# A change to a kernel

A Trainium2 kernel in Tile. Each change is traced through the code before it is run; then its result is given, and at the end why.

## The inputs

From the reference program:

~~~python
kernel_name = 'mk_gnn_preln_d1_gnn_r8_ca77dd'
_drawn_inputs = setup_inputs
def setup_inputs(seed: int=0):
    np.random.seed(seed)
    _w = jnp.asarray
    def _rec_inputs():
        import jax
        import jax.numpy as jnp
        _gk = jax.random.key(seed)
        x = -0.000202 + 1 * jax.random.normal(jax.random.fold_in(_gk, 1), (6250, 128), jnp.float32)
        src = jax.random.randint(jax.random.fold_in(_gk, 2), (200000,), 0, 6250, jnp.int32)
        dst = jnp.minimum((6250 * jax.random.uniform(jax.random.fold_in(_gk, 3), (200000,)) ** 2.0).astype(jnp.int32), 49999)
        _o = jnp.argsort(dst, stable=True)
        src = src[_o]
        dst = dst[_o]
        edge_attr_20 = jax.random.uniform(jax.random.fold_in(_gk, 11), (200000, 20), jnp.float32, 0.0, 1)
        edge_weight1 = jax.random.uniform(jax.random.fold_in(_gk, 13), (200000, 1), jnp.float32, 0.0, 1)
        return (x, src, dst, edge_attr_20, edge_weight1)
    x, src, dst, edge_attr_20, edge_weight1 = _rec_inputs()
    def _L0_gnn_setup():
        import jax, jax.numpy as jnp
        import numpy as np
        N_ATOMS = 6250
        N_PAIRS = 200000
        F = 128
        NF = 128
        RBF = 20
        LOG2 = float(np.log(2.0))
        def shifted_softplus(x):
            return jax.nn.softplus(x) - LOG2
        key = jax.random.key(seed)
        ks = jax.random.split(key, 12)
        inv = lambda n: 1.0 / np.sqrt(n)
        return {'atomic_embedding': jax.random.normal(ks[0], (N_ATOMS, F), jnp.float32), 'pair_indices': jax.random.randint(ks[1], (2, N_PAIRS), 0, N_ATOMS, jnp.int32), 'f_ij': jax.random.uniform(ks[2], (N_PAIRS, RBF), jnp.float32), 'f_ij_cutoff': jax.random.uniform(ks[3], (N_PAIRS, 1), jnp.float32), 'W_in': jax.random.normal(ks[4], (F, NF), jnp.float32) * inv(F), 'W_f1': jax.random.normal(ks[5], (RBF, NF), jnp.float32) * inv(RBF), 'b_f1': jnp.zeros((NF,), jnp.float32), 'W_f2': jax.random.normal(ks[6], (NF, NF), jnp.float32) * inv(NF), 'b_f2': jnp.zeros((NF,), jnp.float32), 'W_o1': jax.random.normal(ks[7], (NF, F), jnp.float32) * inv(NF), 'b_o1': jnp.zeros((F,), jnp.float32), 'W_o2': jax.random.normal(ks[8], (F, F), jnp.float32) * inv(F), 'b_o2': jnp.zeros((F,), jnp.float32)}
    _L0_gnn_all = _L0_gnn_setup()
    _L0_gnn_in = {k: v for k, v in _L0_gnn_all.items() if k in ('W_in', 'W_f1', 'b_f1', 'W_f2', 'b_f2', 'W_o1', 'b_o1', 'W_o2', 'b_o2')}
    del _L0_gnn_all
    return {'x': x, 'src': src, 'dst': dst, 'edge_attr_20': edge_attr_20, 'edge_weight1': edge_weight1, 'L0_gnn_W_in': _L0_gnn_in['W_in'], 'L0_gnn_W_f1': _L0_gnn_in['W_f1'], 'L0_gnn_b_f1': _L0_gnn_in['b_f1'], 'L0_gnn_W_f2': _L0_gnn_in['W_f2'], 'L0_gnn_b_f2': _L0_gnn_in['b_f2'], 'L0_gnn_W_o1': _L0_gnn_in['W_o1'], 'L0_gnn_b_o1': _L0_gnn_in['b_o1'], 'L0_gnn_W_o2': _L0_gnn_in['W_o2'], 'L0_gnn_b_o2': _L0_gnn_in['b_o2']}
def setup_inputs(seed=0):
    import zlib
    import numpy as np
    out = dict(_drawn_inputs(seed))
    spreads = {'L0_gnn_b_f1': (0.0, 0.1),
     'L0_gnn_b_f2': (0.0, 0.1),
     'L0_gnn_b_o1': (0.0, 0.1),
     'L0_gnn_b_o2': (0.0, 0.1)}
    factors = {}
    for name, (base, spread) in spreads.items():
        noise = np.random.default_rng([zlib.crc32(name.encode()), seed]).standard_normal(out[name].shape)
        drawn = base * np.exp(spread * noise) if base else spread * noise
        out[name] = jnp.asarray(drawn.astype(out[name].dtype))
    for name, factor in factors.items():
        out[name] = (out[name] * factor).astype(out[name].dtype)
    return out
~~~

## The kernel

This version passes the check below. Parts that the changes do not touch are left out, as marked.

~~~python
from contextlib import ExitStack
import concourse.bass as bass
import concourse.tile as tile
from concourse import mybir
from concourse._compat import with_exitstack
F32 = mybir.dt.float32
BF16 = mybir.dt.bfloat16
I32 = mybir.dt.int32
I16 = mybir.dt.int16
F16 = mybir.dt.float16
AF = mybir.ActivationFunctionType
ALU = mybir.AluOpType
AX = mybir.AxisListType
PSUM = bass.MemoryType.PSUM
DRAM = bass.MemoryType.DRAM
SP = mybir.EngineType.SP
EPS = 1e-5
P = 128
SC = 1024
SEG = 512
GRP = 16
CAP = 32
# ... lines 23 to 37 stand in the diff
    "over_pe": (1, "PE1"), "over_out": (1, "PE1"), "over_idx": (5, "DM"), "over_dg": (6, "L"), "over_row": (6, "PE2"),
    "over_eq": (1, "D0"), "over_sum": (8, "PE2"), "over_copy": (1, "A0"), "over_ji": (2, "DM"), "over_int": (3, "AX"),
    "so0": (-4, "D2"), "so1": (-2, "D2"), "so2": (-1, "DR"), "evac": (1, "DM"), "unit": (0, "PE2"), "rk_group": (-6, "DR"),
    "rk_local": (-2, "D2"), "rk_count": (-5, "PE2"), "rk_own": (-4, "D0"), "rk_over": (-2, "PE2"), "rk_slot": (-1, "D1"),
    "stat": (-1, "DR"), "rs0": (0, "AX"), "norm": (0, "D2"), "tp": (1, "PE2"), "relu": (2, "AE"), "mm": (2, "PE1"),
    "x1": (3, "L"), "rm": (3, "D0"), "x2": (3, "A2"), "x3": (4, "DR"), "fmax": (-4, "D2"), "f1": (0, "A1"),
    "f2": (0, "D2"), "f3": (1, "A2"), "f4": (1, "D2"), "l_eq": (1, "DM"), "l_count": (2, "PE2"), "l_dup": (1, "D0"),
    "l_scan": (1, "D1"), "l_before": (1, "PE2"), "l_index": (1, "D0"), "l_id": (2, "DR"), "l_place": (4, "PE2"),
    "l_take": (1, "D0"), "l_dg": (0, "AE"), "l_same": (1, "D0"), "l_sum": (1, "PE2"), "l_copy": (1, "L"),
    "l_ji": (1, "DM"), "l_int": (4, "L"),
}
UCLASS = 0
LSHIFT = 0
MAGIC = 12582912.0
BIG = 1024
SW = 16
LEARLY = 12
# ... lines 55 to 60 stand in the diff
PREP_GAP = 9
TAIL_AHEAD = 5
WIN = 21
WSEG = 256
HB = 64
NR = 3 * WIN
NACC = 4
FPARTS = ((0, 3), (3, 2), (5, 1))
CQ = 16
EARLY_N = 256
ZMAX = 60.0
HALF_AT = 64
@with_exitstack
def tile_gnn(ctx: ExitStack, tc: tile.TileContext, x, fB, cT, srcT, srcr, srci, dstr, win_, wf1, wf2, bias, bo1c, wo1,
             wo2, consts, ident, cmap, out, n_edges):
    nc = tc.nc
    N = out.shape[0]
    NP = x.shape[0]
    NB, RB, BE = fB.shape
    EP = NB * BE
    KF = 6 * RB
    K1 = KF + 3
    FE = RB * BE // P
    NSC = EP // SC
    HALF = NSC // 2
    spread = big(NSC)
    NCH = -(-n_edges // P)
    NQ = -(-NCH // 4)
    NPT = NP // P
    groups = node_groups(NP)
    tgroups = [(g * 512, min(4, (NP - g * 512) // P)) for g in range(-(-NP // 512))]
    NG = len(groups)
    caps = base_caps(NP, NSC)
    ACC_R = NP + P
    GN = NP // GRP
    ZR = 10 if ACC_R % 10 == 0 else 1
    ZEARLY = 3
    K1_END, K2_END, K3_END = 0, 16, 100
    Z2, Z3 = range(ZR), range(14, 14 + 3 * ZR, 3)
    mpq = sorted_quads(NQ)
    mpi = {q: n for n, q in enumerate(mpq)}
    ulist = unit_list(mpq)
    units = {u[0] for u in ulist}
    mbufs = [max(len(qs) + sum(q > qs[-1] and q + 4 <= i for q in mpq) for i, s, n, qs in ulist if s // 2 == j)
             for j in range(2)]
    splain = [q for q in range(NQ) if q not in mpi]
    plain = {q: n for n, q in enumerate(splain)}
    NS = len(splain)
    SR = -(-NS // 2)
    LB, LE = listed(NS) if spread else (0, 0)
    CE = min(128, EP // P) if spread else EP // P
    CB = min(4 * NS + 64, EP // P) if spread else 0
    lend = splain[LE - 1] if LE else 0
    scat = [0] * (NQ + 60)
    for q in splain:
        scat[q + (2 if LB <= plain[q] < LE else 4)] += min(4, NCH - 4 * q)
    NW = -(-(LE - LB) // SW)
    LR = P * NW
    ZL = ACC_R // ZR // P
    wsize = [min(SW, LE - LB - SW * w) for w in range(NW)]
    wend = [splain[LB + SW * w + wsize[w] - 1] for w in range(NW)]
    wlag = [LLAG] * (NW - 1) + [LASTLAG]
    for w in range(NW):
        scat[wend[w] + wlag[w] + 4] += 1
    for q in mpq[1::2] + mpq[-1:] * (len(mpq) % 2):
        scat[q + 10] += 1
    RET = max(120, sum(scat) - 64)
    ret_at = min(i for i in range(len(scat)) if sum(scat[:i + 1]) >= RET)
    cp = ctx.enter_context(tc.tile_pool(name="cp", bufs=1))
    dp = ctx.enter_context(tc.tile_pool(name="dp", bufs=1, space=DRAM))
    pg = ctx.enter_context(tc.tile_pool(name="pg", bufs=2))
    edge = ctx.enter_context(ExitStack())
    ld = edge.enter_context(tc.tile_pool(name="ld", bufs=3))
    wk = edge.enter_context(tc.tile_pool(name="wk", bufs=2))
    sp_ = edge.enter_context(tc.tile_pool(name="sp", bufs=4))
    ps = edge.enter_context(tc.tile_pool(name="ps", bufs=2, space=PSUM))
    accs = []
    for k in range(NACC):
        a_ = dp.tile([ACC_R + LR, P], F32, name=f"acc{k}")
        accs.append(a_)
    tab = dp.tile([NP * 3, P], BF16, name="tab")
# ... lines 142 to 162 left out
    accT = cp.tile([P, NP], F32, name="accT")
    zero = cp.tile([P, ACC_R // ZR], F32, name="zero")
    wgtb = cp.tile([P, 1], BF16, name="wgtb")
    iotw = cp.tile([P, GN // 2 + SLOTS], F16, name="iot")
    iot = iotw[:, GN // 2:]
# ... lines 168 to 246 left out
        hps = ps.tile([P, 4, P], F32, tag="B", name="hps", bufs=4)
# ... lines 248 to 257 left out
        xps = ps.tile([P, 4, P], F32, tag="B", name="xps", bufs=4)
# ... lines 259 to 284 left out
        del pst[g]
    def fb_load(b):
        t_ = ld.tile([P, FE], F32, tag="fb", name="fb", bufs=2)
        nc.sync.dma_start(t_, fB[b].rearrange("r e -> (r e)").rearrange("(p e) -> p e", p=P))
        fst[b] = {"f": t_}
    def fb_1(b):
        f3 = wk.tile([P, 3, FE], BF16, tag="f3", name="f3", bufs=2)
        nc.scalar.copy(f3[:, 0], fst[b]["f"])
        fst[b]["f3"] = f3
    def fb_max(b):
        nc.vector.tensor_reduce(fmax[:, b:b + 1], fst[b]["f"] if b in fst else late["fb"], axis=AX.X, op=ALU.max, apply_absolute_value=True)
    def fb_2(b):
        fr = wk.tile([P, FE], F32, tag="fr", name="fr", bufs=1)
        nc.vector.tensor_tensor(fr, fst[b]["f"], fst[b]["f3"][:, 0], op=ALU.subtract)
        fst[b]["fr"] = fr
    def fb_3(b):
        nc.scalar.copy(fst[b]["f3"][:, 1], fst[b]["fr"])
    def fb_4(b):
        f3 = fst[b]["f3"]
        nc.vector.tensor_tensor(f3[:, 2], fst[b]["fr"], f3[:, 1], op=ALU.subtract)
        nc.sync.dma_start(fsd[b].rearrange("g (p e) -> p g e", p=P), f3)
        late["fb"] = fst.pop(b)["f"]
    def seg_of(s):
        return SEG if spread and s < HALF else WSEG
    def load_sc(s):
        pp, hh, nh = s % HALF, s // HALF, min(SC, NQ * SEG - s * SC) // SEG
        top = caps[s]
        u = s % 2
        if u == 0:
            late["rb"] = ld.tile([P, 2, SEG], BF16, tag="rb", name="rb", bufs=2)
        rb, ft = late["rb"], fts[s // 2 % len(fts)]
        if s < 2 or u == 0:
            c = 1 if s < 2 else 2
            n = min(c * SC, NQ * SEG - s * SC)
            b, o = s * SC // BE, s * SC % BE
            for g, m in FPARTS:
                nc.sync.dma_start(ft[g * RB:(g + m) * RB, u * SC:u * SC + n],
                                  fsd[b, :m].rearrange("g (r e) -> (g r) e", r=RB)[:, o:o + n])
            for j in range(2):
                nc.sync.dma_start(rb[j * HB:(j + 1) * HB, u:u + c], reld[s:s + c, j * SEG:(j + 1) * SEG].unsqueeze(0)
                                  .to_broadcast([HB, c, SEG]))
        wn = ld.tile([P, 2, P], BF16, tag="wn", name="wn")
        m = SEG // seg_of(s)
        _, regs = nc.values_load_multi_w_load_instructions(
            base_3[pp:pp + 1, hh, 0:m * nh], engines=[SP], min_val=0, max_val=3 * top,
            skip_runtime_bounds_check_because="three times a place clamped on the chip to [0, top]")
        for k in range(m * nh):
            j, c = divmod(k, m)
            nc.sync.dma_start(wn[j * HB:j * HB + NR, c, :], tab[bass.ds(regs[k], NR), :])
        loads[s] = (ft[:, u * SC:(u + 1) * SC], rb[:, u], wn)
    def s1_pe(q):
        ft = loads[q // 2][0]
        j = q % 2
        z = ps.tile([P, 512], F32, tag="A", name="z", bufs=4)
        nc.tensor.matmul(z, ws, ft[:K1, j * SEG:(j + 1) * SEG], start=True, stop=True)
        st.setdefault(q, {})["z"] = z
    def s1_exp(q):
        a = wk.tile([P, 512], F32, tag="e", name="a", bufs=3)
        nc.scalar.activation(a, st[q]["z"], AF.Exp)
        st[q]["a"] = a
    def s1_ln(q):
        a = st[q]["a"]
        nc.scalar.activation(a, a, AF.Ln, bias=half, scale=0.5)
    def s1_oh(q):
        if q % 2 == 0:
            rb = loads[q // 2][1]
            oh = wk.tile([P, 512], BF16, tag="oh", name="oh")
            v = slice(0, min(2, NQ - q) * HB)
            nc.vector.tensor_scalar(oh[v], rb[v], rowid[v], None, op0=ALU.is_equal)
            late["oh"] = oh
        st[q]["oh"] = late["oh"]
    sbs = {}
    def sb_load(k):
        n = min(2, NS - 2 * k) * SEG
        t_ = ld.tile([P, 2 * SEG], I16, tag="sb", name="sb", bufs=4)
        nc.sync.dma_start(t_[:, :n], src16[k:k + 1, :n].to_broadcast([P, n]))
        sbs[k] = t_
    def plainq(q):
        return q not in mpi and not LB <= plain[q] < LE
    def s1_eq(q):
# ... lines 365 to 372 stand in the diff
        for b in range(2):
            nc.vector.tensor_tensor(eq[:, 2 * b:2 * b + 2],
                                    v[:, 2 * b * P:2 * (b + 1) * P].rearrange("p (i t) -> p t i", t=2),
                                    srcT_sb[:, n * 4 + 2 * b:n * 4 + 2 * b + 2].unsqueeze(2).to_broadcast([P, 2, P]),
                                    op=ALU.is_equal)
        st[q]["eq"] = eq
    lst = {}
    def l_base(w):
        return ACC_R + P * (NW - 1 - w)
    def l_eq(k):
        n = 2 * k
        eq = wk.tile([P, 4, P, 2], BF16, tag="eql", name="eql", bufs=2)
        nc.vector.tensor_tensor(eq, sbs.pop(k).rearrange("p (b i t) -> p b i t", b=4, t=2),
                                srcT_sb[:, n * 4:n * 4 + 8].rearrange("p (b t) -> p b t", t=2).unsqueeze(2)
                                .to_broadcast([P, 4, P, 2]), op=ALU.is_equal)
        lst["eq", k] = eq
    def l_count(g):
        t = ps.tile([P, 512], F32, tag="B", name="lcnt", bufs=4)
        for k in range(2):
            eq = lst.pop(("eq", 2 * g + k))
            for c in range(8):
                nc.tensor.matmul(t[:, 8 * k + c:8 * k + c + 1], eq[:, c // 2, :, c % 2], wgtb, start=True, stop=True)
        lst["cnt", g] = t
    def l_dup(w, g):
        if g == 0:
            lst["dup", w] = sp_.tile([P, 4 * SW], F32, tag="ldup", name="ldup", bufs=2)
        gg = (LB + SW * w) // 4 + g
        nc.vector.tensor_scalar(lst["dup", w][:, 16 * g:16 * g + 16], lst.pop(("cnt", gg))[:, :16], wgt2, None,
                                op0=ALU.is_ge)
    def l_scan(w):
        n = 4 * wsize[w]
        dup = lst["dup", w][:, :n]
        j = sp_.tile([P, 4 * SW], F32, tag="lj", name="lj", bufs=1)[:, :n]
        nc.vector.tensor_tensor_scan(j, dup, dup, 0.0, op0=ALU.add, op1=ALU.max)
        jd = sp_.tile([P, 4 * SW], BF16, tag="ljd", name="ljd", bufs=1)[:, :n]
        nc.vector.tensor_tensor(jd, j, dup, op=ALU.mult)
        tot = sp_.tile([P, 1], BF16, tag="ltot", name="ltot", bufs=1)
        nc.vector.tensor_copy(tot, j[:, n - 1:])
        lst["j", w], lst["jd", w], lst["tot", w] = j, jd, tot
    def l_before(w):
        t = ps.tile([P, 512], F32, tag="B", name="lpre", bufs=4)
        nc.tensor.matmul(t[:, 0:1], tri, lst.pop(("tot", w)), start=True, stop=True)
        lst["pre", w] = t
    def l_index(w):
        n0 = 4 * (LB + SW * w)
        n = 4 * wsize[w]
        dup, j, pre = lst.pop(("dup", w))[:, :n], lst.pop(("j", w)), lst.pop(("pre", w))[:, 0:1]
        row = sp_.tile([P, 4 * SW], F32, tag="lrow", name="lrow", bufs=1)[:, :n]
        nc.vector.tensor_scalar(row, j, pre, None, op0=ALU.add)
        oh = sp_.tile([P, P + LCAP + 1], BF16, tag="loh", name="loh", bufs=1)
        nc.vector.tensor_scalar(oh[:, :P + LCAP], iotl, pre, None, op0=ALU.is_equal)
        bad = sp_.tile([P, 4 * SW], F32, tag="lbad", name="lbad", bufs=1)[:, :n]
        nc.vector.tensor_scalar(bad, row, float(P), None, op0=ALU.is_gt)
        nc.vector.scalar_tensor_tensor(bad, j, float(LCAP), bad, op0=ALU.is_gt, op1=ALU.max)
        nc.vector.tensor_scalar(row, row, float(l_base(w) - 1), None, op0=ALU.add)
        nc.vector.scalar_tensor_tensor(j, row, trash, bad, op0=ALU.subtract, op1=ALU.mult)
        nc.vector.tensor_tensor(row, row, j, op=ALU.subtract)
        nc.vector.tensor_tensor(row, row, dup, op=ALU.mult)
        ji = sp_.tile([P, 4 * SW], I32, tag="lji", name="lji", bufs=2)[:, :n]
        nc.vector.tensor_tensor(ji, row, srcT_sb[:, n0:n0 + n], op=ALU.max)
        nc.vector.tensor_tensor(dropT[:, n0:n0 + n], bad, dup, op=ALU.mult)
        lst["ji", w], lst["oh", w] = ji, oh
    def l_id(w):
        n0 = 4 * (LB + SW * w)
        jd = lst.pop(("jd", w))
        own = sp_.tile([P, LCAP], F32, tag="lown", name="lown", bufs=1)
        n = 4 * wsize[w]
        t = wk.tile([P, 4 * SW], BF16, tag="lsel", name="lsel", bufs=1)[:, :n]
        for k in range(LCAP):
            nc.vector.scalar_tensor_tensor(t, jd, float(k + 1), srcT_sb[:, n0:n0 + n], op0=ALU.is_equal,
                                           op1=ALU.mult, accum_out=own[:, k:k + 1])
        two = sp_.tile([P, LCAP, 2], BF16, tag="ltwo", name="ltwo", bufs=1)
        nc.vector.tensor_copy(two[:, :, 0], own)
        nc.vector.tensor_tensor(two[:, :, 1], own, two[:, :, 0], op=ALU.subtract)
        lst["two", w] = two
    def l_place(w):
        t = ps.tile([P, 512], F32, tag="B", name="lid", bufs=4)
        oh, two = lst.pop(("oh", w)), lst.pop(("two", w))
        for k in range(LCAP):
            o = LCAP - 1 - k
# ... lines 453 to 468 left out
    def l_same(j):
        eq = wk.tile([P, P], F32, tag="leq", name="leq", bufs=1)
        nc.vector.tensor_scalar(eq, mp["L", j].pop("row")[:, :P], idl[:, j:j + 1], None, op0=ALU.is_equal)
        mp["L", j]["eq"] = eq
    def l_sum(j):
        t = ps.tile([P, 512], F32, tag="B", name="lsum", bufs=4)
        for k in range(NACC):
            nc.tensor.matmul(t[:, :P], mp["L", j]["eq"], lst["m", j][:, k], start=(k == 0), stop=(k == NACC - 1))
        nc.tensor.matmul(t[:, P:P + 1], mp["L", j]["eq"], wgt, start=True, stop=True)
# ... lines 478 to 512 left out
    def s2_m(q):
        if q in mpi:
# ... lines 515 to 521 left out
    def s3_pe(q):
# ... lines 523 to 526 left out
        for h in range(2):
            pp = ps.tile([P, 2, 256], F32, tag="B", name="pp", bufs=4)
            for c in range(2):
                k = 2 * h + c
                nc.tensor.matmul(pp[:, c, :129], st[q]["eq"][:, k, :], m[:, k, :129], start=True, stop=True)
# ... lines 532 to 578 left out
    def rank_group(r):
        qs = mpq[RKQ * r:RKQ * r + RKQ]
        nc4 = 4 * len(qs)
        srcf = wk.tile([P, 4 * RKQ], F32, tag="srcf", name="srcf", bufs=1)
        o = 4 * (NS + RKQ * r)
        nc.vector.tensor_scalar(srcf[:, :nc4], srcT_sb[:, o:o + nc4], float(GN // 2), None, op0=ALU.subtract)
        srcf = srcf[:, :nc4]
        cnt = wk.tile([P, 4 * RKQ], F32, tag="cnt", name="cnt", bufs=1)[:, :nc4]
        nc.vector.tensor_scalar(cnt, srcf, 1.0 / GN, 0.5 / GN, op0=ALU.mult, op1=ALU.add)
# ... lines 588 to 592 left out
        rk[r] = {"G": G[:, :nc4], "n": nc4, "qs": qs, "srcf": srcf, "cnt": cnt}
    def rank_local(r):
        nc4 = rk[r]["n"]
        ext = exts[r % 2]
        nc.vector.scalar_tensor_tensor(ext[:, :nc4, 1], rk[r]["cnt"], float(-GN), rk[r]["srcf"], op0=ALU.mult,
# ... lines 598 to 617 left out
        t = ps.tile([P, 512], F32, tag="B", name="rkp", bufs=4)
# ... lines 619 to 623 left out
        nc.vector.tensor_reduce(rank, rk[r]["ps"][:, :n * GRP].rearrange("p (x g) -> p x g", g=GRP), axis=AX.X,
                                op=ALU.max)
# ... lines 626 to 629 left out
        t = ps.tile([P, 512], F32, tag="B", name="rko", bufs=4)
# ... lines 631 to 649 left out
    def perm_oh(q):
        r, j = divmod(mpi[q], RKQ)
# ... lines 652 to 667 left out
    def part_ext(q):
        r, j = divmod(mpi[q], RKQ)
# ... lines 670 to 672 left out
        t = ps.tile([P, 512], F32, tag="B", name="pq", bufs=4)
# ... lines 674 to 677 left out
    def perm_out(q, k):
        h, s = divmod(k, 2)
        if s == 0:
            mp[q]["sg", h] = wk.tile([P, 2, MW], BF16, tag="eq", name="sg", bufs=3)
# ... lines 682 to 689 left out
    def over_pe(q):
        qs = mpq[mpi[q] // 2 * 2:mpi[q] + 1]
        t = ps.tile([P, 512], F32, tag="B", name="po", bufs=4)
        for p in qs:
            for c in range(4):
                nc.tensor.matmul(t[:, :PW], mp[p]["pm"][:, c, GRP * BCAP:], high(mp[p]["pt"][:, c:c + 1, :PW])[:, 0],
                                 start=(p == qs[0] and c == 0), stop=(p == q and c == 3))
        mp[q]["po"] = t
    def over_out(q):
        nc.scalar.copy(mos[mpi[q] // 2 % 2][:, :PW], mp[q].pop("po")[:, :PW])
    def over_idx(q):
        mo = mos[mpi[q] // 2 % 2]
        so = sp_.tile([P, 1], F32, tag="ovs", name="ovs", bufs=5)
        nc.vector.scalar_tensor_tensor(so, mo[:, PW - 1:PW], float(GN), mo[:, PW - 2:PW - 1], op0=ALU.mult, op1=ALU.add)
# ... lines 704 to 708 left out
    def over_row(q):
        t = ps.tile([P, 512], F32, tag="B", name="orow", bufs=4)
        if q in mpi:
            mo = mos[mpi[q] // 2 % 2]
# ... lines 713 to 718 left out
    def over_eq(q):
        eq = wk.tile([P, P], BF16, tag="oeq", name="oeq", bufs=1)
        nc.vector.tensor_scalar(eq, mp[q].pop("row")[:, :P], mp[q]["so"], None, op0=ALU.is_equal)
        mp[q]["eq"] = eq
    def over_sum(q):
        t = ps.tile([P, 512], F32, tag="B", name="osum", bufs=4)
        mo = mos[mpi[q] // 2 % 2]
        nc.tensor.matmul(t[:, :P + 4], mp[q]["eq"], mo[:, 2 * P:], start=True, stop=False)
        nc.tensor.matmul(t[:, :P], mp[q]["eq"], mo[:, P:2 * P], start=False, stop=False)
        nc.tensor.matmul(t[:, :P], mp[q]["eq"], mo[:, :P], start=False, stop=True)
# ... lines 729 to 742 left out
    def unit_oh(s, qs, h):
        for q in qs[h * len(qs) // 3:(h + 1) * len(qs) // 3]:
            so = wk.tile([P, GN], BF16, tag="so", name="so", bufs=RND + 2)
            w = mp[q]["ms", s // 2][:, s % 2].bitcast(F32)
            nc.vector.tensor_scalar(so, iotw[:, :GN], w[:, 3 * P // 2:3 * P // 2 + 1], None, op0=ALU.is_equal)
            mp[q]["oh", s] = so
    un = {}
    def unit_pe(s, qs, half):
# ... lines 751 to 753 left out
                t = ps.tile([P, 512], F32, tag="B", name="un", bufs=4)
                un[s].append(t)
        ts = un[s]
        n = (len(qs) + 1) // 2
        for q in qs[n:] if half else qs[:n]:
            for k in range(3):
                for g in range(4):
                    v = slice(g * CAP, (g + 1) * CAP)
                    nc.tensor.matmul(ts[g][:, :GN], mp[q]["ms", s // 2][v, s % 2, k * P:(k + 1) * P], mp[q]["oh", s][v],
                                     start=(q == qs[0] and k == 0), stop=(q == qs[-1] and k == 2))
    def unit(s, qs, i):
        unit_pe(s, qs, 0)
        if first <= i < NQ:
            s2_pe_x(i)
        unit_pe(s, qs, 1)
    def unit_evac(s, n):
        for g, t in enumerate(un.pop(s)):
            o = (8 * (s % 2) + 4 * (s // 2) + g) * GN
            v = accT[:, o:o + GN]
            if n == 0:
                nc.vector.tensor_copy(v, t[:, :GN])
            else:
                nc.vector.tensor_tensor(v, t[:, :GN], v, op=ALU.add)
    def s3_scatter(q):
        if q in mpi:
# ... lines 779 to 782 left out
        else:
            w, k = divmod(plain[q] - LB, SW)
# ... lines 785 to 813 left out
    with tc.manual_schedule():
        nc.scalar.preload_act_table_set("natural_log_exp_and_others")
        nc.gpsimd.memset(zero, 0.0)
        nc.gpsimd.iota(iotw, pattern=[[1, GN // 2 + SLOTS]], base=-(GN // 2), channel_multiplier=0, allow_small_or_imprecise_dtypes=True)
# ... lines 818 to 907 left out
        iotl = cp.tile([P, P + LCAP], F16, name="iotl")
        def consts_late():
            nc.vector.memset(dropT, 0.0)
            for ext_ in exts:
                nc.vector.memset(ext_, 0.0)
            nc.vector.tensor_scalar(tri, iot[:, :P], lane, None, op0=ALU.is_gt)
            nc.vector.tensor_scalar(trib, iot[:, :P], lane, float(BIG), op0=ALU.is_equal, op1=ALU.mult)
            nc.vector.tensor_tensor(trib, trib, tri, op=ALU.add)
            nc.vector.tensor_scalar(iotp, iot, float(BIG), None, op0=ALU.add)
        def consts_later():
            nc.vector.tensor_reduce(fmax[:, 0:1], fb0, axis=AX.X, op=ALU.max, apply_absolute_value=True)
            nc.vector.memset(onesf, 1.0)
            nc.vector.tensor_copy(wgtb, wgt)
            nc.vector.tensor_scalar(unit2[:, 0], iot[:, :P], lane, None, op0=ALU.is_equal)
            nc.vector.tensor_scalar(unit2[:, 1], iot[:, :P], lane, float(GN), op0=ALU.is_equal, op1=ALU.mult)
            for mo_ in mos:
                nc.vector.tensor_copy(mo_[:, PW:PW + 1], wgt)
            nc.vector.tensor_scalar(iotl, iotw[:, GN // 2:GN // 2 + P + LCAP], float(LCAP - 1), None, op0=ALU.subtract)
        sb_load(0)
        if NQ > 2:
            load_sc(1)
            gate = cp.tile([1, 1], BF16, name="gate")
            nc.gpsimd.tensor_copy(gate, loads[1][2][0:1, 0, 0:1])
        for j in range(ZR):
            zero_piece(nc.gpsimd, 1, j)
        if NB > 1:
            fb_load(1)
        hooks = {}
        def at(i, point, fn, *a):
            hooks.setdefault((i, point), []).append((fn, a))
        def put(name, base, fn, *a, busy=()):
            d, point = AT[name]
            i = max(clear(base + d, busy) if busy else base + d, 0)
            at(i, point, fn, *a)
            return i
        def run(i, point):
            for fn, a in hooks.pop((i, point), []):
                fn(*a)
        at(6 if spread else 0, "D2", rel_ext, 0, rel0)
        at(5 if spread else 0, "D2", consts_later)
        if CE < EP // P:
            w = (CE + 4 * NS) // 2
            for i, a, b in ((8, CE, w), (10, w, 4 * NS), (13, CB, EP // P)):
                at(i, "L", src_cols, a, b)
                at(i + 4, "D2", src_narrow, a, b, nc.vector)
        for b in range(1, -(-NQ // CQ)):
            at(CQ * b - CQ // 2, "L", c_load, b)
        def half_load(k):
            t_ = wk.tile([HALF, SEG], I32, tag="lm", name="half", bufs=2)
            nc.sync.dma_start(t_, dstr[HALF:2 * HALF, k * SEG:(k + 1) * SEG])
            idx[1, k * SEG] = t_
        def half_piece(k):
            lo, hi = k * SEG, (k + 1) * SEG
            rel_ext(1 + k, rel(1, lo, hi, "x3", bufs=1))
        for k in range(2):
            at(HALF_AT + 8 * k if spread else 0, "L", half_load, k)
            at(HALF_AT + 8 * k + 3 if spread else 0, "D2", half_piece, k)
        for j in range(ZR):
            at(Z2[j] if spread else 0, "L", zero_piece, nc.sync, 2, j)
        for j in range(ZR):
            at(Z3[j] if spread else 0, "L", zero_piece, nc.sync, 3, j)
        for g in range(1, NG):
            if not spread:
                xt_load(g)
                for fn in (prep_stat, prep_rs0, prep_norm, prep_tp, prep_relu, prep_mm, prep_x1, prep_rm, prep_x2,
                           prep_x3):
                    fn(g)
                continue
            t0 = prep_start(g)
            at(t0 - 3, "L", xt_load, g)
            put("stat", t0, prep_stat, g)
            put("rs0", t0, prep_rs0, g)
            put("norm", t0, prep_norm, g)
            put("tp", t0, prep_tp, g)
            put("relu", t0, prep_relu, g)
            put("mm", t0, prep_mm, g)
            put("x1", t0, prep_x1, g)
            put("rm", t0, prep_rm, g)
            put("x2", t0, prep_x2, g)
            put("x3", t0, prep_x3, g)
        for b in range(1, NB):
            t0 = 2
            if b > 1:
                t0 = 8 * b - 8
                while t0 + 1 not in mpi or t0 + 1 in units:
                    t0 -= 1
                at(max(6, t0 - 6), "L", fb_load, b)
            if b > 1:
                at(max(8, t0 + AT["fmax"][0]), AT["fmax"][1], fb_max, b)
            else:
                at(7, "D2", fb_max, b)
            put("f1", t0, fb_1, b)
            put("f2", t0, fb_2, b)
            put("f3", t0, fb_3, b)
            put("f4", t0, fb_4, b)
        busy = units | {prep_start(g) + k for g in range(1, NG) for k in range(5)}
        mid = clear(NQ // 2, busy, 2) - 6 if spread else 0
        def late_loads():
            nc.sync.dma_start(bo2b, bias[1:2, :].to_broadcast([P, P]))
            nc.sync.dma_start(bo1_sb, bo1c)
            nc.sync.dma_start(wo1_sb, wo1)
            nc.sync.dma_start(wo2_sb, wo2)
        def late_bias():
            nc.vector.tensor_scalar(nbo1, bo1_sb, -1.0, None, op0=ALU.mult)
            bb = wk.tile([P, 1, P], F32, tag="rm", name="bb", bufs=1)
            nc.vector.tensor_copy(bb[:, 0], bo1_sb.to_broadcast([P, P]))
            bps = ps.tile([P, 4, P], F32, tag="B", name="bps", bufs=4)
            nc.tensor.matmul(bps[:, 0], bb[:, 0], wo2_sb, start=True, stop=True)
            late["bps"] = bps
        def late_add():
            nc.vector.tensor_tensor(bo2b, bo2b, late["bps"][:, 0], op=ALU.add)
        def bound_abs():
            t_ = wk.tile([K1, P], F32, tag="h", name="wabs", bufs=1)
            nc.scalar.activation(t_, w1f, AF.Abs)
            v_ = wk.tile([K1, P], F32, tag="rm", name="wsel", bufs=1)
            nc.vector.tensor_copy(v_, con[:K1, 15:16].to_broadcast([K1, P]))
            late["wabs"] = t_, v_
        def bound_sum():
            t_ = ps.tile([P, 512], F32, tag="B", name="gps", bufs=4)
            nc.tensor.matmul(t_[:, :P], late["wabs"][1], late["wabs"][0], start=True, stop=True)
            late["gps"] = t_
        def bound_max():
            nc.vector.tensor_reduce(zcol[:, 0:1], late["gps"][:, :P], axis=AX.X, op=ALU.max)
        def large_own():
            nc.vector.tensor_reduce(zcol[:, 1:2], fmax, axis=AX.X, op=ALU.max)
            nc.vector.scalar_tensor_tensor(zcol[:, 1:2], zcol[:, 1:2], 1.0, zcol[:, 0:1], op0=ALU.max, op1=ALU.mult)
            nc.vector.tensor_scalar(zcol[:, 2:3], zcol[:, 1:2], ZMAX, None, op0=ALU.is_gt)
        def large_any():
            t_ = ps.tile([P, 512], F32, tag="B", name="lps", bufs=4)
            nc.tensor.matmul(t_[:, 0:1], onesf, zcol[:, 2:3], start=True, stop=True)
            late["lps"] = t_
        def large_all():
            nc.vector.tensor_scalar(zcol[:, 3:4], late["lps"][:, 0:1], 0.0, None, op0=ALU.is_gt)
        def r0_load(g):
            o, T = tgroups[g]
            t_ = ld.tile([P, 4, P], F32, tag="fb", name="r0t", bufs=2)
            nc.sync.dma_start(wide(t_[:, :T], T), rows(accs[0], o, T))
            pst["r", g] = t_
        def r0_tp(g):
            T = tgroups[g][1]
            tp = ps.tile([P, 4, P], F32, tag="B", name="rtp", bufs=4)
            for t in range(T):
                nc.tensor.transpose(tp[:, t, :], pst["r", g][:, t, :], idt)
            pst["p", g] = tp
        def r0_add(g):
            o, T = tgroups[g]
            v = nodes(accT, o, T)
            nc.vector.tensor_tensor(v, tiles(pst["p", g], T), v, op=ALU.add)
        def x_load(k):
            tag, n = (("pt", 3), ("pt", 3), ("pm", 2), ("pm", 2))[k]
            t_ = pg.tile([P, MW, 4] if tag == "pt" else [P, 4, 2 * P], F32, tag=tag, name="xl", bufs=3 if tag == "pt" else 2)
            v = t_.rearrange("p a b -> p (a b)")
            g0 = sum((3, 3, 2, 2)[:k])
            for g in range(g0, min(g0 + n, len(tgroups))):
                o, T = tgroups[g]
                xl[g] = v[:, (g - g0) * 512:(g - g0 + 1) * 512].rearrange("p (t f) -> p t f", f=P)
                nc.sync.dma_start(wide(xl[g][:, :T], T), rows(x, o, T))
        def x_last(g):
            o, T = tgroups[g]
            xl[g] = fts[(g - 10) // 2].bitcast(F32)[:, (g - 10) % 2 * 4 * P:((g - 10) % 2 + 1) * 4 * P].rearrange("p (t f) -> p t f", f=P)
            nc.sync.dma_start(wide(xl[g][:, :T], T), rows(x, o, T))
        def x_bias(g):
            T = tgroups[g][1]
            v = xl[g][:, :T]
            nc.vector.tensor_tensor(v, v, bo2b.unsqueeze(1).to_broadcast([P, T, P]), op=ALU.add)
        if spread:
            k = clear(mid + 9, busy, 2)
            at(k - 1, "D2", bound_abs)
            at(k, "PE2", bound_sum)
# ... lines 1077 to 1097 left out
        for g in range(len(tgroups)):
            i = clear(max(r0_at + 1, ret_at + 12), units)
# ... lines 1100 to 1103 left out
        for r in range(1 if min(2, NQ) and spread else 0, -(-len(mpq) // RKQ)):
# ... lines 1105 to 1109 left out
            k = put("rk_count", i, rank_count, r, busy=units)
            k = max(k + 1, i + AT["rk_own"][0])
            at(k, AT["rk_own"][1], rank_own, r)
            k = clear(max(k, i + AT["rk_over"][0]), units)
# ... lines 1114 to 1117 left out
        for k in range(1, -(-NS // 2)):
            if not LB <= 2 * k < LE:
                at(max(0, splain[2 * k] - 4), "L", sb_load, k)
        for w in range(NW):
            for g in range(wsize[w] // 4):
                n = LB + SW * (w - 1) + 4 * g - LSHIFT
                i = splain[n] + 2 if w else 7 + 3 * g
                while w and (i not in mpi or i in units):
                    i -= 1
                for k in range(2):
                    kk = (LB + SW * w + 4 * g) // 2 + k
                    at(max(0, i + k - 2), "L", sb_load, kk)
                    put("l_eq", i + k, l_eq, kk)
                i = put("l_count", i, l_count, (LB + SW * w) // 4 + g, busy=units)
                k = put("l_dup", i, l_dup, w, g)
            i = put("l_scan", i, l_scan, w)
            i = put("l_before", i - 1, l_before, w, busy=units)
            put("l_index", i, l_index, w)
            assert i + 1 <= splain[LB + SW * w] + 1
            put("l_id", i, l_id, w)
            i = put("l_place", i, l_place, w, busy=units)
            put("l_take", i, l_take, w)
            i = clear(max(wend[w] + wlag[w], ulist[-1][0] + 1 if w == NW - 1 else 0), units)
# ... lines 1141 to 1144 left out
            k = clear(i + AT["l_sum"][0], units)
# ... lines 1146 to 1154 left out
        for q in mpq:
# ... lines 1156 to 1159 left out
            if q + 4 in units:
# ... lines 1161 to 1172 left out
            if mpi[q] % 2 or q == mpq[-1]:
                k = mpq[mpi[q] + 1] if mpi[q] + 1 < len(mpq) else q + 3
# ... lines 1175 to 1178 left out
                k = put("over_row", q, over_row, q, busy=units)
                put("over_eq", k, over_eq, q)
                k = put("over_sum", q, over_sum, q, busy=units)
# ... lines 1182 to 1186 left out
        for k, (i, s, n, qs) in enumerate(ulist):
            for h in range(3):
                d, point = AT[f"so{h}"]
                at(max(i + d, ulist[k - 1][0] if k else 0), point, unit_oh, s, qs, h)
            put("unit", i, unit, s, qs, i)
# ... lines 1192 to 1229 left out
        for i in range(max(NQ + 7, last + 22, r0_end + 2, lend + 24)):
# ... lines 1231 to 1240 left out
            if first <= i - 1 < NQ and i - 1 not in units:
# ... lines 1242 to 1281 left out
            if first <= i - 2 < NQ and i - 2 not in mpi and not plainq(i - 2):
# ... lines 1283 to 1302 left out
    with tc.For_i(0, redo, 1):
        anew = nc.values_load(flagi[:, 1:2], min_val=0, max_val=1, skip_runtime_bounds_check_because="0 or 1")
        with tc.For_i(0, anew, 1):
            nc.vector.memset(accT, 0.0)
# ... lines 1307 to 1311 left out
        with tc.For_i(0, trips, 1) as ci:
# ... lines 1313 to 1363 left out
            eq = wk.tile([P, P], F32, tag="eq", name="feq", bufs=3)
            nc.vector.tensor_tensor(eq, sb, scol.to_broadcast([P, P]), op=ALU.is_equal)
            pp = ps.tile([P, 132], F32, tag="B", name="fpp", bufs=4)
            nc.tensor.matmul(pp[:, :129], eq, m[:, :129], start=True, stop=True)
# ... lines 1368 to 1380 left out
    with tc.manual_schedule():
# ... lines 1382 to 1391 left out
            nc.gpsimd.tensor_tensor(a2[:, :T], a2[:, :T], tl[g][3][:, :T], op=ALU.add)
        def t_sum2(g):
            T = tgroups[g][1]
            a1 = tl[g][1]
            eng = nc.vector if g % 2 else nc.gpsimd
            eng.tensor_tensor(a1[:, :T], a1[:, :T], tl[g][2][:, :T], op=ALU.add)
        def t_tp(g):
            tp = pt.tile([P, 4, P], F32, tag="tp", name="tp")
            for t in range(tgroups[g][1]):
                nc.tensor.transpose(tp[:, t, :], tl[g][1][:, t, :], idt)
            tl[g]["tp"] = tp
        def t_cp(g):
            o, T = tgroups[g]
            oT = tk.tile([P, 4, P], F32, tag="oT", name="oT")
            nc.vector.tensor_tensor(tiles(oT, T), tiles(tl[g]["tp"], T), nodes(accT, o, T), op=ALU.add)
            tl[g]["oT"] = oT.rearrange("p t f -> p (t f)")
        def t_z(g):
            w = tgroups[g][1] * P
            z = pt.tile([P, 512], F32, tag="z", name="tz", bufs=4)
            nc.tensor.matmul(z[:, :w], wo1_sb, tl[g]["oT"][:, :w], start=True, stop=True)
            tl[g]["z"] = z
        def t_ln(g):
            w = tgroups[g][1] * P
            z = tl[g]["z"]
            e = tk.tile([P, 512], F32, tag="e", name="te")
            nc.scalar.activation(e[:, :w], z[:, :w], AF.Abs, bias=bo1_sb)
            nc.scalar.activation(e[:, :w], e[:, :w], AF.Exp, scale=-1.0)
            l = tk.tile([P, 512], F32, tag="l", name="tl")
            nc.scalar.activation(l[:, :w], e[:, :w], AF.Ln, bias=half, scale=0.5)
            tl[g]["l"] = l
        def t_act(g):
            w = tgroups[g][1] * P
            a = tk.tile([P, 512], F32, tag="a", name="ta")
            nc.vector.scalar_tensor_tensor(a[:, :w], tl[g]["z"][:, :w], nbo1, tl[g]["l"][:, :w], op0=ALU.max,
                                           op1=ALU.add)
            tl[g]["act"] = a
        def t_y(g):
            y = pt.tile([P, 4, P], F32, tag="y", name="ty")
            for t in range(tgroups[g][1]):
                nc.tensor.matmul(y[:, t, :], tl[g]["act"][:, t * P:(t + 1) * P], wo2_sb, start=True, stop=True)
            tl[g]["y"] = y
        def t_out(g):
            o, T = tgroups[g]
            w = T * P
            y = tk.tile([P, 4, P], F32, tag="yo", name="yo")
            nc.vector.tensor_tensor(y[:, :T], tl[g]["y"][:, :T], xl[g][:, :T], op=ALU.add)
            if N - o >= w:
                nc.sync.dma_start(rows(out, o, T), wide(y[:, :T], T))
            else:
                n = min(T, 2)
                for h in range(T // n):
                    b = o + h * n * P
                    full, rest = divmod(min(max(N - b, 0), n * P), n)
                    if full:
                        nc.sync.dma_start(out[b:b + full * n, :].rearrange("(p t) f -> p t f", t=n),
                                          y[:full, h * n:(h + 1) * n])
                    if rest:
                        nc.sync.dma_start(out[b + full * n:b + full * n + rest, :].rearrange("(p t) f -> p t f", p=1),
                                          y[full:full + 1, h * n:h * n + rest])
            del tl[g]
        for g in range(min(TAIL_AHEAD, TG)):
            for k in (1, 2, 3):
                t_load(g, k)
        for j in range(-1, TG + 4):
            if TAIL_AHEAD <= j + TAIL_AHEAD < TG:
                for k in (1, 2, 3):
                    t_load(j + TAIL_AHEAD, k)
            if j + 1 < TG:
                t_sum1(j + 1)
                t_sum2(j + 1)
            if 0 <= j < TG:
                t_tp(j)
            if 0 <= j - 1 < TG:
                t_cp(j - 1)
                t_z(j - 1)
            if 0 <= j - 3 < TG:
                t_act(j - 3)
                t_y(j - 3)
            if 0 <= j - 1 < TG:
                t_ln(j - 1)
# ... lines 1472 to 1478 stand in the diff
    return qs
def unit_rounds(qs, a):
    out = [qs[:a]] if a else []
    n = max(1, (len(qs) - a + RND - 1 - RLAST) // RND)
    return out + [qs[a + RND * r:a + RND * (r + 1)] for r in range(n - 1)] + [qs[a + RND * (n - 1):]]
UCLASSES = (lambda i, g: i in g and i - 3 not in g, lambda i, g: i in g, lambda i, g: i not in g,
            lambda i, g: True, lambda i, g: i not in g and i - 3 not in g)
def unit_list(qs):
    end = qs[-1]
    grouped = set(qs)
    todo = []
    for j in range(2):
        rounds = unit_rounds(qs, UOFF * j)
        for n, m in enumerate(rounds):
            if m:
                last = n == len(rounds) - 1
                step = 2 if last else min(RND // 2, (rounds[n + 1][-1] - m[-1]) / 2)
                a = m[-1] + ULAG
                todo += [(max(a + int(k * step), UFIRST[2 * j + k]), last, 2 * j + k, n, m) for k in range(2)]
    out, used = [], set()
    for a, last, s, n, m in sorted(todo, key=lambda t: (t[0], t[2])):
        while a in used or a - 1 in used or (not last and a <= end and not UCLASSES[UCLASS](a, grouped)):
            a += 1
        used.add(a)
        out.append((a, s, n, m))
    return sorted(out, key=lambda t: t[0])
def listed(ns):
    return LEARLY, ns // 4 * 4
def unit_its(qs):
    return {u[0] for u in unit_list(qs)} if qs else set()
def clear(i, busy, n=1):
    while any(i + k in busy for k in range(n)):
        i += 1
    return i
def node_groups(n):
    first = min(EARLY_N, n)
    return [(0, first // P)] + [(o, min(2, (n - o) // P)) for o in range(first, n, 256)]
def big(n_sc):
    return n_sc >= 64
def prep_start(g):
    busy = unit_its(sorted_quads(4 * PREP_GAP * (g + 8)))
    return clear(7 + PREP_GAP * (g - 1), busy, 2) - 1
def base_caps(n, n_sc):
    groups = node_groups(n)
    caps = []
    for s in range(n_sc):
        ready = n
        if big(n_sc) or s < 2:
            for g in range(1, len(groups)):
                if prep_start(g) + 3 >= 2 * s - 4:
                    ready = groups[g][0]
                    break
        caps.append(ready - WIN)
    return caps
def _layout(inputs):
    import numpy as np
    p = "L0_gnn_"
    x = np.asarray(inputs["x"])
    src, dst = np.asarray(inputs["src"]), np.asarray(inputs["dst"])
    f, c = np.asarray(inputs["edge_attr_20"]), np.asarray(inputs["edge_weight1"])
    n, e = x.shape[0], src.shape[0]
    rb = f.shape[1]
    be = 4 * SC
    np_ = -(-n // P) * P
    ep = -(-e // be) * be
    pad = ep - e
    xp = np.pad(x, ((0, np_ - n), (0, 0)))
    fp = np.pad(f, ((0, pad), (0, 0)))
    srcp = np.concatenate([src, (np.arange(pad) * (n // P) % n).astype(src.dtype)])
    dstp = np.pad(dst, (0, pad), mode="edge")
    n_sc = ep // SC
    caps = np.array(base_caps(np_, n_sc), np.float32)
    lane = np.arange(P)
    con = np.zeros((P, 16), np.float32)
    con[:, 0] = lane % HB // 3
    con[:, 1] = np.power(3.0, 63.0 - lane)
    con[:, 2] = 2.0 * con[:, 1]
    con[:, 3] = np_ + lane
    con[:, 4] = 0.5
    con[:, 13] = lane
# ... lines 1559 to 1562 left out
    nq = -(-nch // 4)
    mq = sorted_quads(nq)
    order = [q for q in range(nq) if q not in mq] + mq + list(range(nq, ep // P // 4))
# ... lines 1566 to 1577 left out
    return {
# ... lines 1579 to 1583 left out
        "srci": srcp.reshape(-1, 2, P).transpose(0, 2, 1).reshape(-1, SEG)[order].reshape(-1, SC),
# ... lines 1585 to 1612 left out
~~~

## The check

Each version is built for the chip and then run in the instruction-level simulator with its race detector on. The run must end, and the outputs must be finite and agree with the reference within bounds. A version can fail by a data race, a semaphore race, a deadlock, NaN or inf, wrong values, a read of memory that it has not written, or a refusal by the build. The simulator fills memory that was never written with NaN and refuses most reads of bytes that still belong to an earlier tile. Tile gives a tile its slot at its first write; tiles of one tag take their slots in the order in which the code first writes them, while other ready work may be reordered; a deadlock over slots is found when the kernel is built.

## Change 1, to the kernel above

~~~diff
--- before.py
+++ after.py
@@ -23,15 +23,16 @@
 BCAP = 16
 OVC = 128
 SLOTS = GRP * BCAP + OVC
-MP0 = 2
-MPGAPS = (2,) * 21 + (1, 2, 2)
+MPEARLY = (2, 4, 5, 7, 8, 10, 11, 13, 14)
+MP0 = 16
+MPGAPS = (2,)
 MPEND = 1
 RND = 8
 RLAST = 2
 RKQ = 8
 ULAG = 7
 UOFF = RND // 2
-UFIRST = (24, 24, 22, 26)
+UFIRST = (18, 18, 16, 22)
 AT = {
     "pm": (1, "D2"), "rem1": (2, "DM"), "rem2": (2, "DR"), "ext": (2, "AX"), "p0": (3, "PE2"), "p1": (3, "PE2"),
     "p2": (4, "PE1"), "p3": (4, "PE1"), "o0": (4, "A0"), "o1": (4, "A0"), "o2": (5, "L"), "o3": (5, "A0"), "rg0": (4, "A1"), "rg1": (5, "A1"),
@@ -55,6 +56,7 @@
 LLAG = 12
 LASTLAG = 5
 LCAP = 7
+EQ_AT = (4, 0, 12, 8)
 LZERO = (9, 11, 13, 41)
 PW = 387
 MW = 388
@@ -365,8 +367,9 @@
         if not plainq(q):
             return
         n = plain[q]
-        if n < min(LB, NP // SEG):
-            eq = accT[:, n * SEG:(n + 1) * SEG].rearrange("p (c f) -> p c f", c=4)
+        if n < min(LB, 10):
+            o = EQ_AT[n // 3] * GN + n % 3 * SEG
+            eq = accT[:, o:o + SEG].rearrange("p (c f) -> p c f", c=4)
         else:
             eq = wk.tile([P, 4, P], F32, tag="eq", name="eq", bufs=3)
         v = sbs[n // 2][:, n % 2 * SEG:(n % 2 + 1) * SEG]
@@ -1472,7 +1475,7 @@
             if 0 <= j - 4 < TG:
                 t_out(j - 4)
 def sorted_quads(nq):
-    qs, q = [], MP0
+    qs, q = [e for e in MPEARLY if e < nq - MPEND], MP0
     while q < nq - MPEND:
         qs.append(q)
         q += MPGAPS[(len(qs) - 1) % len(MPGAPS)]
~~~

### Trace

1. The diff, in order.
 - `MPEARLY`, `MP0 = 16`, `MPGAPS = (2,)` change which quads take the permuted path (`mpq`). Many hooks placed from `mpi`, `splain`, `ulist` move.
 - `UFIRST` lowers the first unit iterations.
 - `EQ_AT = (4, 0, 12, 8)` is new.
 - `s1_eq` puts early equality masks at other columns of `accT` and bounds them by 10 instead of 12. Masks n = 10, 11 go to tag `eq` of `wk`.
 - `sorted_quads` starts with the early list, both in the kernel and in `_layout`.

2. Sizes. N = 6250 gives NP = 6272, GN = 392. EP = 200704, NSC = 196, `spread` true, NCH = 1563, NQ = 391. New `mpq` is 2, 4, 5, 7, 8, 10, 11, 13, 14, 16, 18, ..., 388: 9 + 187 = 196 quads, so NS = 195. The former pattern gave 198 and NS = 193. LE is 192 in both, so NW = 12 and the last `wsize` is 4. Plain quads by n: 0, 1, 3, 6, 9, 12, 15, 17, 19, 21, 23, 25, 27.

3. Does the host order still agree with the kernel? `_layout` forms `order` from `sorted_quads(nq)`, the same function, and `nq` is 391. The new quads are all below 390 and strictly increasing. It agrees.

4. Do the `accT` mask regions fit? `o = EQ_AT[n // 3] * GN + n % 3 * SEG`. n = 0..2 covers 1568..3103, n = 3..5 covers 0..1535, n = 6..8 covers 4704..6239, n = 9 covers 3136..3647. Each block of four units is 1568 wide and three masks take 1536. No overlap, and 6239 is below 6272.

5. When are those regions overwritten by `unit_evac`? Round zero of j = 1 is 2, 4, 5, 7: s = 2 asks for max(14, 16) = 16. `UCLASSES[0]` refuses 16 because 13 is grouped, 17 is plain, so it lands at 18. Round zero of j = 0 ends at 13: s = 0 at 20, s = 1 at 24. s = 3 at 22. Evacuations are at 19, 21, 23, 25.
 The block of s = 2 starts at 4 * 392 and holds plain quads 0, 1, 3. s = 0 holds 6, 9, 12. s = 3 starts at 12 * 392 and holds 15, 17, 19. s = 1 starts at 8 * 392 and holds 21. `scat` counts ordinary plain scatters at q + 4, so their products are issued by then. The tightest is quad 19 against 23, then 21 against 25. The exact `s3_pe` iteration is left out; the mapping matches the order of the evacuations, with each region given to quads four or more iterations earlier. The first round writes by `tensor_copy`, so mask values do not leak into sums.

6. Masks n = 10, 11 in `wk` tag `eq`: same shape [P, 4, P] F32 and the tag's usual allocation, written before `s3_pe` reads `st[q]["eq"]`. That closes.

7. Unit buffers. `mbufs` is recomputed. For j = 0: s = 0 at 20 gives 8 + 2, s = 1 at 24 gives 8 + 4 = 12. For j = 1: 9 at 18, 11 at 22, then 12 at 32. Steady units stand at 28, 32, 36, 40. Tag `so` has 10 slots. Around iteration 18, unit 18 holds 4 masks and unit 20 has asked for 2 + 3, which makes 9. Its last 3 come at 19, after unit 18's products. No cycle.

8. List assertion. For w = 0, g = 3: i = 16, `l_count` at 18 is busy, so 19. `l_scan` is at 20, `l_before` at 20 is busy, so 21. `assert i + 1 <= splain[12] + 1` reads 22 <= 28. For later w, with s the fourth anchor, i is at most s + 6 against s + 8. It holds.

9. PSUM tag B in the dense part. At iteration 8, quad 4 writes `p2`, `p3`, quad 5 writes `p0`, `p1`, and prep group 1 writes `xps` (t0 = 6, `mm` at 8). At least five tiles compete for four slots. Is that a cycle? The awaited readers are `o2` and `o3` of quad 4 at 9, which need only products already issued. Units already write four tiles of this tag at PE2 in steady state. On the printed lines it is a stall.

10. The overflow pipeline uses persistent buffers: `mos[mpi[q] // 2 % 2]`, two in all. One pair's buffer is rewritten two pairs later. Pair ends are the odd indices of `mpq`: 4, 7, 10, 13, 16, 20, 24. Two pairs apart is now 6 iterations early on. Formerly the shortest was 7 (for example 40 to 47, or 44 to 51), otherwise 8.

11. Where is the buffer written? `k = mpq[mpi[q] + 1]` is the next grouped quad, and `over_pe`, `over_out` have offset (1, "PE1"). The calls are left out. A base of q would put `over_pe` at q + 1, before `ext` at q + 2 fills what `mp[p]["pt"]` supplies, so the base that fits is k. The former list gives `over_out` at 50 for quad 47, at 46 for quad 44, at 54 for quad 51: always at least 10 after the older pair end.
 The last reader is `over_sum`, offset 8 at "PE2" from q, moved by a unit to 9 at most. Old margin: at least one whole iteration.

12. The new list. Quad 4: `over_sum` at 12, reading `mos[0]` in three matmuls (`mo[:, 2 * P:]`, `mo[:, P:2 * P]`, `mo[:, :P]`). Quad 10: index 5, 5 // 2 % 2 = 0, the same buffer; the next grouped quad is 11, so `over_out(10)` falls at 12, "PE1".
 Quad 7: sum at 15; quad 13's `over_out` with k = 14 also at 15, `mos[1]`. Quad 10: sum at 18 is busy, so 19; quad 16's `over_out` with k = 18 at 19, `mos[0]`. Quad 13: sum at 21; quad 20's with k = 22 at 23, clear again.

13. Which comes first within iteration 12? The point loop is left out. The numbered names, and `l_scan` at D1 before `l_before` at PE2 in one iteration, suggest PE1 early and PE2 late. In that order `over_out(10)` is traced first, so the dependency tracking orders the overwrite before the read. Quad 4's selection matrix `mp[q]["eq"]`, built from its own rows, then multiplies quad 10's overflow values. No race and no stale slot: finite sums of the wrong edges.

14. Would it be visible? A quad has 512 edges over 16 node groups, about 32 per group, with bounded slots and random `src`. Overflow rows are to be expected, and the affected pairs (ends 4, 7, 10) write them to destinations with no later correction shown.

15. Weighing. The `accT` mapping, unit placement, buffer counts and list assertion hold. The unclosed place is the two-buffer `mos` reuse, whose distance shrank from at least 10 iterations to exactly the iteration of the last read. It yields wrong values if PE1 precedes PE2, and is harmless if not. The forecast leans to finite wrong values, with real uncertainty from the omitted loop.

Verdict before the run: it gives wrong values (chance of passing: 46 in 100).

### Result

The version deadlocked.

~~~text
DeadlockException: Deadlock detected!
Tile fr_1482 (needed by I-1483, InstTensorTensor from kernel.py::300) is waiting for a slot of tag 'fr' (without tag= or offset=, a tile's tag is its name) of pool 'wk' (bufs=1); all of that tag's slots are held by fr_1480.
Tile pq_1556 (needed by I-1557, InstMatmult from kernel.py::678) is waiting for a slot of tag 'B' of pool 'ps' (bufs=4); all of that tag's slots are held by hps_1547, lcnt_1451, orow_1550, pq_1553.
If the tiles on a line above must be live at the same time, raise bufs= for their tag or give some of them another tag.
  line 1612, in kernel: with tile.TileContext(nc) as tc:
~~~

## Trying a fix

The first line names `fr` of `wk`, with one slot: `fr_1482` waits while `fr_1480` holds it. Both are written by `fb_2`. For b = 3 the backward search starts at 16 and stops at 15, since quad 16 is grouped and no unit. For b = 4 it starts at 24; the new `mpq` and `UFIRST` put units at 24, 22, 20 and 18, so it too falls to 15. Both `fb_2` calls then stand at (15, "D2"), while `fb_4(3)`, which must release the first `fr`, stands at 16 on the same VectorE queue. The second line, `pq_1556` on `B`, is likely its consequence: `lcnt_1451` and `orow_1550` need VectorE readers. One repair is to keep the blocks apart. Bounding the search at 8 * b - 11, where later blocks already stop, does so without moving units or quads.

~~~diff
--- before.py
+++ after.py
@@ -993,5 +993,5 @@
             if b > 1:
                 t0 = 8 * b - 8
-                while t0 + 1 not in mpi or t0 + 1 in units:
+                while t0 > 8 * b - 11 and (t0 + 1 not in mpi or t0 + 1 in units):
                     t0 -= 1
                 at(max(6, t0 - 6), "L", fb_load, b)
~~~

Block 4 moves to 21, between block 3 at 15 and block 5 at 29; its load falls at 15 and its last stage at 22, still before its nominal limit. Each `fr` is then read before the next one is written. The stage shares iteration 22 with a unit, which costs no slot of these tags. The larger risk is what the deadlock hid: the `mos` reuse of step 12, and the crowded tag `B` near iteration 16. Chance of passing: 50 in 100.

The patched version passed the check.

The run confirms that keeping the blocks apart removes both waits; it was not run on a chip. The bound cures the fault: `t0` lies between 8 * b - 11 and 8 * b - 8 for b > 1, so neighbours stay at least 5 apart. Block 4 gives up avoiding units. That the `B` line was a consequence, which rested partly on left-out lines, agrees with the pass. The list placement's `while w and (i not in mpi or i in units)` has no such bound.

## Why change 1 failed

The deciding rule is the order of one queue joined to one slot. Under `tc.manual_schedule()` VectorE keeps the traced order, so a `fb_2` traced ahead of the preceding block's `fb_4` waits for a release that stands behind it. The traced order comes from the printed hooks and the slot shortage from the message; that VectorE keeps the traced order is inferred from `tc.manual_schedule()`, and it fits the message and the pass. Before the change the first unit stood at 22, which left 20 free: block 4 stopped at 19, after block 3's `fb_4`.

On a chip. The build stops while the instructions are being ordered, so no program exists and nothing reaches a chip.

The trace in hindsight. No step visited `while t0 + 1 not in mpi or t0 + 1 in units`. Step 1 said that many hooks placed from `mpi` and `ulist` move, and step 5 worked out the first four units, yet the numbers were never put through this search. Step 7 examined `mbufs` and `so` and closed with "No cycle"; step 9 examined tag `B` at iteration 8; no step examined the single-slot tag `fr`.

Steps 11 to 14 made `mos` reuse the finding, on an inferred base for `over_out` and an inferred order of the points within iteration 12. The patched version keeps the same `MPEARLY`, `AT` offsets and two `mos` buffers, so it has the same placement there, and its outputs agreed. The predicted failure by wrong values is not borne out. Step 15 was wrong to say that the buffer counts hold and to call the `mos` reuse the unclosed place: the one slot of `fr` did not suffice, and the printed lines are enough to compute that.

To carry over. When a change moves the set of busy iterations, run each backward-searching placement loop for consecutive indices. Check that no call needs a slot while all slots of its tag are held and the release is traced later on the same engine, or waits for work that is. Two calls on one iteration that share a `bufs=1` tag are the plainest case.
